# A change to a kernel

A Trainium2 kernel in raw Bass. Each change is traced through the code before it is run; then its result is given, and at the end why.

## The inputs

From the reference program:

~~~python
kernel_name = 'mk_gnn_resnorm_d2_gnn_r64_6d0bc6'
~~~

The reference program's inputs, by name, type and shape:

~~~text
x: float32 [100000, 64]
src: int32 [25000]
dst: int32 [25000]
edge_attr_32: float32 [25000, 32]
edge_weight: float32 [25000]
edge_weight_n2: float32 [25000]
L0_gnn_W: float32 [64, 64]
L0_gnn_b: float32 [64]
L0_gnn_deg_coeff: float32 [2]
L0_gnn_coeff_param: float32 [3]
L0_gnn_scale_param: float32 [1]
L1_gnn_We1: float32 [64, 160]
L1_gnn_be1: float32 [64]
L1_gnn_We2: float32 [64, 64]
L1_gnn_be2: float32 [64]
L1_gnn_Wn1: float32 [64, 128]
L1_gnn_bn1: float32 [64]
L1_gnn_Wn2: float32 [64, 64]
L1_gnn_bn2: float32 [64]
~~~

## The kernel

This version passes the check below. Parts that the changes do not touch are left out, as marked.

~~~python
import concourse.bass as bass
from concourse import mybir
from contextlib import ExitStack
F32 = mybir.dt.float32
I32 = mybir.dt.int32
BF16 = mybir.dt.bfloat16
ALU = mybir.AluOpType
ACT = mybir.ActivationFunctionType
AXX = mybir.AxisListType.X
class Chain:
    def __init__(self, eng, sem):
        self.eng, self.sem, self.n, self.passed = eng, sem, 0, 0
    def mark(self, ins):
        ins.then_inc(self.sem, 1)
        self.n += 1
        return self.n
    def need(self, n):
        self.eng.wait_ge(self.sem, self.passed + n)
        self.eng.nop(nofuse=True)
    def step(self, ins):
        self.need(self.mark(ins))
def wait(eng, sem, value):
    if isinstance(value, int) and value <= 0:
        return
    eng.wait_ge(sem, value)
    eng.nop(nofuse=True)
LAG, B_LAG = 5, 9
B_STEPS = 36
def over_groups(eng, groups, body, chain=None, per_pass=0, step=2, lag=LAG):
    passes = (groups - lag) // step
    assert lag + step * passes == groups and step % 2 == 0
    for i in range(lag):
        body(i, i % step, i // 2, i // step)
    n = chain.n if chain else 0
    with eng.Fori(0, passes) as k:
        if chain:
            chain.passed = k * per_pass
        for r in range(lag, lag + step):
            body(k * step + r, r % step, k * (step // 2) + r // 2, k + r // step)
    if chain:
        assert chain.n - n == per_pass, chain.n - n
        chain.n, chain.passed = n + passes * per_pass, 0
    for i in range(groups, groups + lag):
        body(i, i % step, i // 2, i // step)
def straight(groups, body, step, lag=LAG):
    for i in range(groups + lag):
        body(i, i % step, i // 2, i // step)
def gnn(nc, x, src, dst, edge_attr, edge_w, edge_w2, W, b, deg_coeff, coeff_param, scale_param,
        We1, be1, We2, be2, Wn1, bn1, Wn2, bn2, out):
    N, F = x.shape
    E, EF = edge_attr.shape
    P = 128
    T = -(-E // P)
    G = 4
    GROUPS = T // G
    assert T == GROUPS * G
    FULL = E // T
    REST = E - FULL * T
    assert FULL == P - 1
    R = 8
    CH = P * R
    CHUNKS = -(-N // CH)
    EARLY = 24
    MORE_STEPS = CHUNKS - EARLY + LAG
    STEPS = [tuple(range(i * MORE_STEPS // GROUPS, (i + 1) * MORE_STEPS // GROUPS)) if i < GROUPS
# ... lines 66 to 68 left out
    EPS_LN, EPS_SIM = 1e-5, 1e-8
    SPLIT, LOW = 65023.5, 255.5
    PAD_KEY = N + P - 1
    SKIP = 1 << 20
    C = 2 * P
    assert P * C >= T * P and T < C and T * P <= 1 << 15 and PAD_KEY < 2 * 65024
    FILLER = float(2.0 ** 127)
    META = EF + 2
    ROW = META + F
    PIECE, RING = 14, 9
    assert T % PIECE == 0
    ROUNDS = T // PIECE
    ZR = -(-(N + 2 * P) // (GROUPS * P)) * P
    sums_all = nc.dram_tensor("prop_sums", [GROUPS * ZR + T * P, F], F32, kind="Internal").ap()
    sums = sums_all[0:GROUPS * ZR, :]
    prop = nc.dram_tensor("prop_sorted", [T * P, F], F32, kind="Internal").ap()
    meta = nc.dram_tensor("edge_rows", [T * P, ROW], F32, kind="Internal").ap()
    ctx = ExitStack()
    with ctx:
        def sb(name, shape, dt=F32):
            return ctx.enter_context(nc.sbuf_tensor(name, shape, dt))
        def ps(name):
            return ctx.enter_context(nc.psum_tensor(name, [P, 512], F32))
        def sem(name):
            return ctx.enter_context(nc.semaphore(name))
        ident = sb("ident", [P, P])
        lane = sb("lane", [P, 1], I32)
        edge_no = sb("edge_no", [P, T], I32)
# ... lines 97 to 114 left out
        PARTS = (0, 32, 64)
# ... lines 116 to 147 left out
        AT = 9 * 2 * F
# ... lines 149 to 153 left out
        ZW = ZR // P * F
# ... lines 155 to 165 left out
        xt = [sb(f"xt{q}", [P, G * P]) for q in range(2)]
        wh = sb("wh", [P, G, 2 * F])
        wd = [sb(f"wd{q}", [P, G, F]) for q in range(2)]
        sq = sb("sq", [P, G, 2 * F])
        n2 = sb("n2", [P, G, 2])
        dot = [sb(f"dot{q}", [P, G]) for q in range(2)]
        sc1 = sb("sc1", [P, G])
        sc2 = sb("sc2", [P, G])
        msgl = sb("msgl", [P, G, 2 * F])
        links = sb("links", [F, G * P])
        run = [sb(f"run{q}", [F, G * P]) for q in range(2)]
        sm = [sb(f"sm{q}", [P, G, F]) for q in range(2)]
        carry = sb("carry", [F, 2])
        NE = 3 * G
        raw = sb("raw", [P, NE + 2 * R])
        rv = sb("rv", [P, NE + 2 * R])
        ry = sb("ry", [P, NE + 2 * R])
        rw = sb("rw", [P, NE + 2 * R])
        xd = sb("xd", [P, R * F])
        xdt = sb("xdt", [P, R * F])
        zd = [sb(f"zd{q}", [P, R * F]) for q in range(2)]
        sqd = sb("sqd", [P, R * F])
        x1d = [sb(f"x1d{q}", [P, R * F]) for q in range(2)]
        x1t = sb("x1t", [P, R * F])
        hd = sb("hd", [P, R * F])
        vd = [sb(f"vd{q}", [P, R * F]) for q in range(2)]
        sqv = sb("sqv", [P, R * F])
        od = sb("od", [P, R * F])
        pl = [a[:, :].rearrange("p (g f) -> p g f", g=G) for a in (xd, xdt)]
        x1e = sqd[:, :].rearrange("p (g f) -> p g f", g=G)
        ht = x1d[0][:, :]
        mores = [x1t[0:F, :], hd[0:F, :], od[0:F, :], links[:, :]]
        efg = vd[0][:, 0:P]
        eft = vd[1][:, 0:P]
        sqo = sqv[:, 0:G * F]
        pg = [xg[0][:, :, 0:F], xg[1][:, :, 0:F]] + [a[:, 0:G * F].rearrange("p (g f) -> p g f", g=G) for a in zd]
        res = [a[:, :, :] for a in sm] + [a[:, P:P + G * F].rearrange("p (g f) -> p g f", g=G) for a in vd]
        p_t, p_x, p_w, p_z, p_s, p_d, p_e, p_o = (ps(n) for n in
                                                  ("p_t", "p_x", "p_w", "p_z", "p_s", "p_d", "p_e", "p_o"))
        src_pad = sem("src_pad"); pads_set = sem("pads_set"); zero_set = sem("zero_set"); consts_set = sem("consts_set")
        src_in = sem("src_in"); edges_in = sem("edges_in"); params_in = sem("params_in")
        rows_in = sem("rows_in"); weights_in = sem("weights_in"); ef_in = sem("ef_in")
        sums_zero = sem("sums_zero"); base_set = sem("base_set"); row_set = sem("row_set"); dst_in = sem("dst_in")
        piece_x = [sem(f"piece_x{k}") for k in range(RING)]; piece_out = [sem(f"piece_out{k}") for k in range(RING)]
        wt_ps = sem("wt_ps"); wt_set = sem("wt_set"); weights_set = sem("weights_set")
        exps = sem("exps"); exp_in = sem("exp_in")
        order_set = sem("order_set"); order_ps = sem("order_ps"); order_read = sem("order_read")
        key_set = sem("key_set"); prev_set = sem("prev_set"); shifts_in = sem("shifts_in")
        at_set = sem("at_set"); flags_set = sem("flags_set")
        dve_chain = sem("dve_chain"); pool_chain = sem("pool_chain")
        xd_in = sem("xd_in"); xd_t = sem("xd_t"); xdt_set = sem("xdt_set"); zd_ps = sem("zd_ps")
        zd_set = sem("zd_set"); sqd_set = sem("sqd_set"); var1_set = sem("var1_set"); x1d_set = sem("x1d_set"); x1d_t = sem("x1d_t")
        x1t_set = sem("x1t_set"); hd_ps = sem("hd_ps"); hd_set = sem("hd_set"); od_ps = sem("od_ps")
        vd_set = sem("vd_set"); sqv_set = sem("sqv_set"); var2_set = sem("var2_set")
        od_set = sem("od_set"); od_out = sem("od_out")
        a_edge = sem("a_edge"); a_xg = [sem("a_xg0"), sem("a_xg1")]
        a_xt_ps = sem("a_xt_ps"); a_xt = sem("a_xt"); a_wh_ps = sem("a_wh_ps"); a_wh = sem("a_wh")
        a_y = sem("a_y"); a_dot = sem("a_dot"); a_n2 = sem("a_n2")
        a_link = sem("a_link"); a_msg = sem("a_msg"); a_msg_ps = sem("a_msg_ps"); a_links = sem("a_links")
        a_run = sem("a_run"); a_sum_ps = sem("a_sum_ps"); a_sum = sem("a_sum")
        a_acc = [sem("a_acc0"), sem("a_acc1")]; a_lin = [sem("a_lin0"), sem("a_lin1")]; a_chain = sem("a_chain")
        b_pl = [sem("b_pl0"), sem("b_pl1")]; b_pg = [sem(f"b_pg{k}") for k in range(4)]
        b_more = sem("b_more"); b_pl_ps = sem("b_pl_ps"); b_mores = sem("b_mores"); b_run = sem("b_run")
        b_sum_ps = sem("b_sum_ps"); b_v = sem("b_v"); b_sq = sem("b_sq"); b_var = sem("b_var"); b_var2 = sem("b_var2"); b_x1 = sem("b_x1")
        b_ef = sem("b_ef"); b_ef_ps = sem("b_ef_ps"); b_eft = sem("b_eft")
        b_xt_ps = sem("b_xt_ps"); b_xt = sem("b_xt"); b_h_ps = sem("b_h_ps"); b_h = sem("b_h")
        b_m_ps = sem("b_m_ps"); b_m = sem("b_m"); b_agg = sem("b_agg"); b_carry = sem("b_carry"); b_n_ps = sem("b_n_ps"); b_n = sem("b_n")
        b_o_ps = sem("b_o_ps"); b_sqo = sem("b_sqo"); b_out = sem("b_out")
        b_sct = [sem(f"b_sct{k}") for k in range(4)]; b_chain = sem("b_chain")
        def live(i):
            return not isinstance(i, int) or 0 <= i < GROUPS
        def alive(d):
            return not isinstance(d, int) or 0 <= d < CHUNKS
        def least(a, b):
            return min(a, b) if isinstance(a, int) else a
        def grp(i):
            return bass.ds(i * G, G)
        def back(i):
            return bass.ds(i * -G + (GROUPS - 1) * G, G)
        PIECES = ((0, FULL // 16 * 16, T), (FULL // 16 * 16, FULL, T), (FULL, P, REST))
        def load_edges(eng, to, of, done, w=1):
            for lo, hi, n in PIECES:
                of_rows = of[lo * T:lo * T + (hi - lo) * n]
                if w == 1:
                    of_rows = of_rows.rearrange("(p t) -> p t", t=n)
                else:
                    of_rows = of_rows.rearrange("(p t) f -> p (t f)", t=n)
                eng.dma_start(to[lo:hi, 0:n * w], of_rows).then_inc(done, 16)
        def row(a, n=P):
            return a.rearrange("(a f) -> a f", a=1).to_broadcast([n, a.shape[0]])
        def chunk(a, r0):
            return a[bass.ds(r0, CH), :].rearrange("(p r) f -> p (r f)", r=R)
        def chunk_no(k, c, lag):
            return EARLY + c - lag
        def chunk_row(d):
            return d * CH + (ROW0 - EARLY * CH) if not isinstance(d, int) or d >= EARLY else min(d * CH, ROW0 - CH)
        def early_steps():
            return [(0, s - EARLY) for s in range(EARLY)]
        def piece(n):
            return slice(n * PIECE, (n + 1) * PIECE)
        def flipped(a):
            n = a.shape[-1]
            assert a.ap[-1][0] == 1
            return bass.AP(a.tensor, a.offset + (n - 1), list(a.ap[:-1]) + [[-1, n]])
        N_ROWS, N_WEIGHT = 9, 14
        block = ctx.enter_context(nc.Block())
        @block.sync
        def _(sp):
            zeroed = []
            def zero_sums(pieces):
                for _ in range(min(pieces, GROUPS - len(zeroed))):
                    c = len(zeroed)
                    sp.dma_start(sums[c * ZR:(c + 1) * ZR, :].rearrange("(p r) f -> p (r f)", p=P), zero)\
                        .then_inc(sums_zero, 16)
                    zeroed.append(c)
# ... lines 281 to 298 left out
            assert len(rows) == N_ROWS
            for to, of in rows:
                sp.dma_start(to, of).then_inc(rows_in, 16)
            loads = [(stage[0:F, 0, 0:F], We1[:, F:P]), (stage[0:F, 0, F:P], We1[:, 0:F])]
            loads += [(stage[0:F, 1 + j, EF * j:EF * (j + 1)], We1[:, P:P + EF]) for j in range(G)]
# ... lines 304 to 307 left out
            assert len(loads) == N_WEIGHT
            for to, of in loads:
                sp.dma_start(to, of).then_inc(weights_in, 16)
            sp.wait_ge(zero_set, 3)
            def store_rows(n):
                k = n % RING
                sp.wait_ge(row_set, n + 1)
                sp.wait_ge(piece_x[k], 16 * PIECE * (n // RING + 1))
                sp.dma_start(meta.rearrange("(p t) w -> p t w", t=T)[:, piece(n), :], row_ring[k])\
                  .then_inc(piece_out[k], 16)
            def load(k, c):
                d = chunk_no(k, c, 0)
                if alive(d):
                    wait(sp, xd_t, d)
                    sp.dma_start(xd[:, :], chunk(x, chunk_row(d))).then_inc(xd_in, 16)
            LOADS_FIRST = (3, 6, 8, 11, 14, 16, 19, 21)
# ... lines 324 to 330 left out
            def body_a(i, r, h, k):
                q = r % 2
                steps = STEPS[i]
                load(k, steps[0])
                if live(i - 3):
                    wait(sp, a_sum, i - 3 + 1)
                    sp.dma_start(prop[bass.ds((i - 3) * (G * P), G * P), :].rearrange("(g p) f -> p g f", p=P),
                                 sm[1 - q][:, :, :]).then_inc(a_lin[1 - q], 16)
                if len(steps) > 1:
                    load(k, steps[1])
            def body_b(i, r, h, k):
                q = r % 2
                if live(i):
                    wait(sp, b_pl_ps, i - 1)
                    sp.dma_start(pl[q][:, :, 0:F],
                                 prop[bass.ds(i * -(G * P) + (GROUPS - 1) * (G * P), G * P), :]
                                 .rearrange("(g p) f -> p g f", p=P)).then_inc(b_pl[q], 16)
# ... lines 348 to 355 left out
        def _(pool):
# ... lines 357 to 372 left out
            nc.gpsimd.memset(zero, 0.0).then_inc(zero_set, 1)
            def gather(to, table, index, done):
                nc.gpsimd.indirect_dma_start(to, None, table, bass.IndirectOffsetOnAxis(ap=index, axis=0))\
                    .then_inc(done, 16)
            def scatter(table, index, of, done):
                nc.gpsimd.indirect_dma_start(table, bass.IndirectOffsetOnAxis(ap=index, axis=0), of, None)\
                    .then_inc(done, 16)
            def scatter_some(table, index, of, done):
                nc.gpsimd.indirect_dma_start(table, bass.IndirectOffsetOnAxis(ap=index, axis=0), of, None,
                                             bounds_check=N - 1, oob_is_err=False).then_inc(done, 16)
            def tiles(i):
                return range(i * G, (i + 1) * G)
# ... lines 385 to 430 left out
        def _(pe):
            mm, tr = nc.tensor.matmul, nc.tensor.transpose
            pe.wait_ge(consts_set, 2)
            for n in range(2 * 8 + 1):
                pe.wait_ge(order_set, 2 * n + 2)
                tr(p_d[:, 0:P], order[0][:, 0:P], ident[:, :])
                tr(p_d[:, P:C], order[0][:, P:C], ident[:, :]).then_inc(order_ps, 1)
                if n == 9:
                    pe.wait_ge(weights_in, 16 * N_WEIGHT)
                    for k in range(9):
                        w_last = tr((p_w, p_z, p_s)[k // 4][:, (k % 4) * P:(k % 4 + 1) * P], stage[:, k, :],
                                    ident[:, :])
                    w_last.then_inc(wt_ps, 1)
            pe.wait_ge(weights_set, 1)
            pe.wait_ge(wt_set, 1)
            pe.wait_ge(order_read, 1)
            def rows_in_psum(p, kind, n):
                mm(p[:, 0:n * F], ones_b[:, :], rows8[:, kind, 0:n, :].rearrange("a r f -> a (r f)"),
                   start=True, stop=False)
            def with_row(p, left, right, kind):
                rows_in_psum(p, kind, R)
                for k in range(4):
                    s = slice(k * P, (k + 1) * P)
                    last_mm = mm(p[:, s], left[:, s], right, start=False, stop=k == 3)
                return last_mm
            def dense_in(k, c):
                d = chunk_no(k, c, 0)
                if alive(d):
                    wait(pe, xd_in, d * 16 + 16)
                    wait(pe, xdt_set, d)
                    for j in range(4):
                        last_mm = tr(p_d[:, j * P:(j + 1) * P], xd[:, j * P:(j + 1) * P], ident[:, :])
                    last_mm.then_inc(xd_t, 1)
            def dense_z(k, c):
                d = chunk_no(k, c, 1)
                if alive(d):
                    wait(pe, xdt_set, d + 1)
                    wait(pe, zd_set, d)
                    with_row(p_e, xdt, z_w[:, :], ROW_Z).then_inc(zd_ps, 1)
            def dense_t(k, c):
                d = chunk_no(k, c, 3)
                if alive(d):
                    wait(pe, x1d_set, d + 1)
                    wait(pe, x1t_set, d)
                    of = x1d[(EARLY + c - 3) % 2]
                    for j in range(4):
                        last_mm = tr(p_x[:, j * P:(j + 1) * P], of[:, j * P:(j + 1) * P], ident[:, :])
                    last_mm.then_inc(x1d_t, 1)
            def dense_h(k, c):
                d = chunk_no(k, c, 3)
                if alive(d):
                    wait(pe, x1t_set, d + 1)
                    wait(pe, hd_set, d)
                    mm(p_t[:, :], wt[:, 7, :], x1t[:, :], start=True, stop=True).then_inc(hd_ps, 1)
            def dense_o(k, c):
                d = chunk_no(k, c, 3)
                if alive(d):
                    wait(pe, hd_set, d + 1)
                    wait(pe, vd_set, d)
                    with_row(p_o, hd, n2_w[:, :], ROW_N2).then_inc(od_ps, 1)
# ... lines 491 to 497 left out
            def body_a(i, r, h, k):
                q = r % 2
                steps = STEPS[i]
                if live(i):
# ... lines 502 to 504 left out
                    for j in range(G):
                        last_mm = tr(p_t[:, j * P:(j + 1) * P], xg[q][:, j, META:META + 2 * F], ident[:, :])
                    last_mm.then_inc(a_xt_ps, 1)
                wait(pe, a_y, least(i, GROUPS))
                dense_z(k, steps[0])
                if alive(chunk_no(k, steps[0], 3)):
                    wait(pe, a_run, least(i - 1, GROUPS))
                    wait(pe, a_links, least(i - 1, GROUPS))
                dense_t(k, steps[0])
                dense_in(k, steps[0])
                if alive(chunk_no(k, steps[0], 3)):
                    wait(pe, a_xt, least(i + 1, GROUPS))
                dense_h(k, steps[0])
                if live(i):
# ... lines 519 to 527 left out
                    last_mm.then_inc(a_wh_ps, 1)
                    wait(pe, zd_set, least(chunk_no(k, steps[0], 1) + 1, CHUNKS))
                    with_row(p_e, xt[0], z_w[:, :], ROW_Z).then_inc(a_wh_ps, 1)
                dense_o(k, steps[0])
                if len(steps) > 1:
                    wait(pe, a_y, least(i + 1, GROUPS))
                    dense_z(k, steps[1])
                    dense_t(k, steps[1])
                    dense_in(k, steps[1])
                    if alive(chunk_no(k, steps[1], 3)):
                        wait(pe, a_xt, least(i + 1, GROUPS))
                    dense_h(k, steps[1])
                if live(i - 2):
                    wait(pe, a_run, i - 2 + 1)
                    wait(pe, a_sum, i - 2)
                    for j in range(G):
                        last_mm = mm(p_s[:, (G + j) * F:(G + j + 1) * F], run[q][:, j * P:(j + 1) * P], centre[:, :],
                                     start=True, stop=True)
                    last_mm.then_inc(a_sum_ps, 1)
                if live(i - 1):
                    wait(pe, a_msg, i - 1 + 1)
                    wait(pe, a_link, i - 1 + 1)
                    wait(pe, x1t_set, least(chunk_no(k, steps[-1], 3) + 1, CHUNKS))
                    for j in range(G):
                        last_mm = tr(p_x[:, j * P:(j + 1) * P], msgl[:, j, :], ident[:, :])
                    last_mm.then_inc(a_msg_ps, 1)
                if len(steps) > 1:
                    dense_o(k, steps[1])
            def body_b(i, r, h, k):
                q = r % 2
                if live(i):
                    wait(pe, b_pl[q], (h + 1) * 16)
                    wait(pe, b_more, i + 1)
                    wait(pe, b_mores, i)
                    wait(pe, b_run, i)
                    for j in range(G):
                        last_mm = tr(p_x[:, j * P:(j + 1) * P], pl[q][:, j, :], ident[:, :])
                    last_mm.then_inc(b_pl_ps, 1)
                if live(i - 2):
                    wait(pe, b_xt, i - 2 + 1)
                    wait(pe, b_eft, i - 2 + 1)
                    wait(pe, b_h, i - 2)
                    mm(p_w[:, :], wt[:, 0, :], xt[q][:, :], start=True, stop=False)
                    for j in range(G):
                        last_mm = mm(p_w[:, j * P:(j + 1) * P], wt[:, 1 + j, :], eft, start=False, stop=j == G - 1)
                    last_mm.then_inc(b_h_ps, 1)
                if live(i - 3):
                    wait(pe, b_agg, i - 3 + 1)
                    wait(pe, b_n, i - 3)
                    mm(p_e[:, :], wt[:, 6, :], xt[1 - q][:, :], start=True, stop=True).then_inc(b_n_ps, 1)
                if live(i):
                    wait(pe, b_run, i + 1)
                    wait(pe, b_v, i)
                    for j in range(G):
                        last_mm = tr(p_s[:, j * F:(j + 1) * F], run[q][:, j * P:(j + 1) * P], ident[0:F, 0:F])
                    last_mm.then_inc(b_sum_ps, 1)
                if live(i - 2):
                    wait(pe, b_h, i - 2 + 1)
                    wait(pe, b_agg, i - 2)
                    mm(p_z[:, :], wt[:, 5, :], ht, start=True, stop=True).then_inc(b_m_ps, 1)
                if live(i - 1):
                    wait(pe, b_x1, i)
                    wait(pe, b_xt, i - 1)
                    for j in range(G):
                        last_mm = tr(p_t[:, j * P:(j + 1) * P], x1e[:, j, :], ident[:, :])
                    last_mm.then_inc(b_xt_ps, 1)
                    wait(pe, b_ef, i)
                    wait(pe, b_eft, i - 1)
                    tr(p_d[:, 0:P], efg, ident[:, :]).then_inc(b_ef_ps, 1)
                if live(i - 3):
                    wait(pe, b_n, i - 3 + 1)
                    wait(pe, b_out, i - 3)
                    rows_in_psum(p_o, ROW_N2, G)
                    for j in range(G):
                        last_mm = mm(p_o[:, j * F:(j + 1) * F], xt[1 - q][:, j * P:(j + 1) * P], n2x[:, :], start=False,
                                     stop=j == G - 1)
                    last_mm.then_inc(b_o_ps, 1)
            straight(GROUPS, body_a, 4)
            over_groups(pe, GROUPS, body_b, step=4, lag=B_LAG)
        @block.scalar
        def _(act):
            A = nc.scalar.activation
            act.wait_ge(exp_in, 1)
            A(par_work[:, 0:4], par_work[:, 0:4], ACT.Exp)
            A(tmp_a, tmp_a, ACT.Exp).then_inc(exps, 1)
            act.wait_ge(exps, 1)
            A(par_work[:, 3:4], par_work[:, 3:4], ACT.Ln, bias=1.0)
            A(tmp_a, tmp_a, ACT.Ln, bias=1.0).then_inc(exps, 1)
            act.wait_ge(exps, 2)
            A(warm[:, :], par_work[0:1, 3:4], ACT.Silu)
            act.wait_ge(dst_in, 48)
            act.wait_ge(ef_in, 48)
            act.wait_ge(base_set, 1)
            def edge_part(n):
                k = n % RING
                wait(act, piece_out[k], 16 * (n // RING))
                nc.scalar.copy(row_ring[k][:, :, 0:EF], ef_st.rearrange("p (t f) -> p t f", f=EF)[:, piece(n), :])
                nc.scalar.copy(row_ring[k][:, :, EF], base[:, piece(n)])
                nc.scalar.copy(row_ring[k][:, :, EF + 1].bitcast(I32), dst_i[:, piece(n)]).then_inc(row_set, 1)
            for n in range(RING):
                edge_part(n)
            act.wait_ge(wt_ps, 1)
            nc.scalar.copy(wt[:, 0:4, :].rearrange("p k f -> p (k f)"), p_w[:, :])
            nc.scalar.copy(wt[:, 4:8, :].rearrange("p k f -> p (k f)"), p_z[:, :])
            nc.scalar.copy(wt[:, 8, :], p_s[:, 0:P]).then_inc(wt_set, 1)
            act.wait_ge(key_set, 1)
            act.wait_ge(prev_set, 1)
# ... lines 635 to 641 left out
            def dense_xt(k, c):
                d = chunk_no(k, c, 0)
                if alive(d):
                    wait(act, xd_t, d + 1)
                    wait(act, zd_ps, d)
                    nc.scalar.copy(xdt[:, :], p_d[:, :]).then_inc(xdt_set, 1)
            def dense_sq(k, c):
                d = chunk_no(k, c, 1)
                if alive(d):
                    wait(act, zd_ps, d + 1)
                    wait(act, var1_set, d)
                    A(sqd[:, :], p_e[:, :], ACT.Square).then_inc(sqd_set, 1)
                    wait(act, x1d_set, d - 1)
                    nc.scalar.copy(zd[(EARLY + c - 1) % 2][:, :], p_e[:, :]).then_inc(zd_set, 1)
            def dense_x1t(k, c):
                d = chunk_no(k, c, 3)
                if alive(d):
                    wait(act, x1d_t, d + 1)
                    wait(act, hd_ps, d)
                    nc.scalar.copy(x1t[:, :], p_x[:, :]).then_inc(x1t_set, 1)
            def dense_silu(k, c):
                d = chunk_no(k, c, 3)
                if alive(d):
                    wait(act, hd_ps, d + 1)
                    wait(act, od_ps, d)
                    A(hd[:, :], p_t[:, :], ACT.Silu, bias=bn1_col[:, :]).then_inc(hd_set, 1)
            def dense_sqv(k, c):
                d = chunk_no(k, c, 4)
                if alive(d):
                    wait(act, vd_set, d + 1)
                    wait(act, var2_set, d)
                    A(sqv[:, :], vd[(EARLY + c - 4) % 2][:, :], ACT.Square).then_inc(sqv_set, 1)
            def store(k, c):
                d = chunk_no(k, c, 5)
                if alive(d):
                    wait(act, od_set, d + 1)
                    wait(act, od_out, d * 16)
                    act.dma_start(chunk(out, chunk_row(d)), od[:, :]).then_inc(od_out, 16)
# ... lines 680 to 690 left out
            def body_a(i, r, h, k):
                q = r % 2
                steps = STEPS[i]
                if live(i):
                    wait(act, a_xt_ps, i + 1)
                    wait(act, a_wh_ps, i * 2)
                    nc.scalar.copy(xt[0][:, :], p_t[:, :]).then_inc(a_xt, 1)
                    wait(act, a_xg[q], (h + 1) * (32 * G))
                    nc.scalar.copy(edge[:, grp(i), :], xg[q][:, :, 0:EF + 1])
                    nc.scalar.copy(dst_at[:, grp(i)], xg[q][:, :, EF + 1].bitcast(I32)).then_inc(a_edge, 1)
                dense_sq(k, steps[0])
                dense_x1t(k, steps[0])
                if live(i - 1):
                    wait(act, a_msg_ps, i - 1)
                    nc.scalar.copy(msgl[:, :, F:2 * F],
                                   link[:, grp(i - 1)].unsqueeze(2).to_broadcast([P, G, F])).then_inc(a_link, 1)
                dense_sqv(k, steps[0])
                dense_silu(k, steps[0])
                if live(i):
# ... lines 710 to 712 left out
                    wait(act, a_msg, i - 1)
                    nc.scalar.copy(wd[q][:, :, :], p_w[:, :].rearrange("p (g f) -> p g f", g=G)[:, :, 0:F])\
                        .then_inc(a_wh, 1)
                dense_xt(k, steps[0])
                store(k, steps[0])
                if live(i):
                    wait(act, a_wh_ps, i * 2 + 2)
                    nc.scalar.copy(y_all[:, grp(i), :].rearrange("p g f -> p (g f)"), p_e[:, :]).then_inc(a_y, 1)
                if len(steps) > 1:
                    dense_sq(k, steps[1])
                    dense_x1t(k, steps[1])
                    dense_silu(k, steps[1])
                if live(i - 1):
                    wait(act, a_msg_ps, i - 1 + 1)
                    wait(act, a_run, i - 1)
                    nc.scalar.copy(links[:, :], p_x[F:P, :]).then_inc(a_links, 1)
                if len(steps) > 1:
                    dense_sqv(k, steps[1])
                    dense_xt(k, steps[1])
                    store(k, steps[1])
            def flags(i, q):
                if live(i):
                    wait(act, b_pl_ps, i - 1)
                    nc.scalar.copy(pl[q][:, :, F:2 * F],
                                   more_too[:, bass.ds(i * -G + GROUPS * G, G)].unsqueeze(2).to_broadcast([P, G, F]))\
                        .then_inc(b_more, 1)
            def body_b(i, r, h, k):
                q = r % 2
                if isinstance(i, int) and i == 0:
                    flags(0, 0)
                if isinstance(i, int) and i == 2:
                    act.wait_ge(od_out, 16 * CHUNKS)
                    act.wait_ge(a_run, GROUPS)
                if live(i):
                    wait(act, b_pl_ps, i + 1)
                    wait(act, b_agg, i - 3)
                    nc.scalar.copy(mores[r], p_x[F:P, :]).then_inc(b_mores, 1)
                if not isinstance(i, int) or i + 1 < GROUPS:
                    flags(i + 1, 1 - q)
                if live(i - 2):
                    wait(act, b_h_ps, i - 2 + 1)
                    wait(act, b_m_ps, i - 2)
                    A(ht, p_w[:, :], ACT.Silu, bias=be1_col[:, :]).then_inc(b_h, 1)
                if live(i - 3):
                    wait(act, b_n_ps, i - 3 + 1)
                    wait(act, b_carry, i - 3 + 1)
                    A(xt[1 - q][0:F, :], p_e[0:F, :], ACT.Silu, bias=bn1_col[0:F, :]).then_inc(b_n, 1)
                if live(i):
                    wait(act, b_v, i + 1)
                    wait(act, b_var, i)
                    A(sq[:, :, :], wh[:, :, :], ACT.Square).then_inc(b_sq, 1)
                if live(i - 1):
                    wait(act, b_ef_ps, i)
                    wait(act, b_h_ps, i - 1)
                    nc.scalar.copy(eft, p_d[:, 0:P]).then_inc(b_eft, 1)
                if live(i):
                    wait(act, b_ef_ps, i)
                    nc.scalar.copy(efg.rearrange("p (g f) -> p g f", g=G), edge[:, back(i), 0:EF]).then_inc(b_ef, 1)
                if live(i - 2):
                    wait(act, b_m_ps, i - 2 + 1)
                    A(p_z[0:F, :], p_z[0:F, :], ACT.Silu, bias=be2_col[:, :]).then_inc(b_m, 1)
                if live(i - 3):
                    wait(act, b_o_ps, i - 3 + 1)
                    wait(act, b_var2, i - 3)
                    A(sqo, p_o[:, 0:G * F], ACT.Square).then_inc(b_sqo, 1)
                if live(i - 1):
                    wait(act, b_xt_ps, i)
                    wait(act, b_o_ps, i - 3 + 1)
                    nc.scalar.copy(xt[1 - q][:, :], p_t[:, :]).then_inc(b_xt, 1)
            straight(GROUPS, body_a, 4)
            act.wait_ge(xd_in, 16 * CHUNKS)
            act.wait_ge(zd_ps, CHUNKS)
            act.wait_ge(od_ps, CHUNKS)
            act.wait_ge(od_set, CHUNKS)
            over_groups(act, GROUPS, body_b, step=4, lag=B_LAG)
        @block.vector
        def _(dve):
            V = nc.vector
            TT, TS, STT, TTS = V.tensor_tensor, V.tensor_scalar, V.scalar_tensor_tensor, V.tensor_tensor_scan
            ch = Chain(dve, dve_chain)
            V.memset(src_i[96:P, :], PAD_KEY).then_inc(src_pad, 1)
            ch.step(V.memset(order[0][:, T:C], FILLER))
            dve.wait_ge(consts_set, 1)
            for k in range(7):
                t = ch.mark(TS(bits[:, k:k + 1], lane[:, :], k, 1, ALU.logical_shift_right, ALU.bitwise_and))
            ch.need(t)
            ch.step(TS(signs[:, :], bits[:, :], -2.0, 1.0, ALU.mult, ALU.add))
            ch.mark(TT(turn[:, 0:6], signs[:, 0:6], signs[:, 1:7], ALU.mult))
# ... lines 801 to 804 left out
            ch.step(TS(low, src_f, SPLIT, None, ALU.subtract))
            ch.step(STT(low, low, -1.0, low, ALU.mult, ALU.max))
            ch.step(TS(low.bitcast(I32), low, LOW, None, ALU.add))
            ch.mark(TS(sgn, sgn, 1.0, signs[:, 0:1], ALU.add, ALU.mult))
# ... lines 809 to 812 left out
            def pairs(a, bit):
                v = a.rearrange("p (a two b) -> p a two b", two=2, b=1 << bit)
                return v[:, :, 0, :], v[:, :, 1, :]
            def mirrored(a, bit):
                low_half, high_half = pairs(a, bit)
                return low_half, flipped(high_half)
            at = [0, 0]
            def compare(split, bit, done=None):
                lo, hi = split(order[at[0]], bit)
                at[0] = 1 - at[0]
                lo_to, hi_to = split(order[at[0]], bit)
                lower, higher = TT(lo_to, lo, hi, ALU.min), TT(hi_to, lo, hi, ALU.max)
                if done:
                    lower.then_inc(done, 1)
                    higher.then_inc(done, 1)
                else:
                    ch.mark(lower)
                    ch.step(higher)
            def turned(steps):
                at[1] += 1
                dve.wait_ge(order_ps, at[1])
                at[0] = steps % 2
                ch.step(V.tensor_copy(order[at[0]], p_d[:, 0:C]))
            def stage_of_columns(bits_of, split=pairs):
                for bit in bits_of:
                    compare(split if bit == bits_of[0] else pairs, bit)
# ... lines 839 to 851 left out
            dve.wait_ge(exps, 2)
            ch.step(STT(tmp_b, ew2, 0.0, tmp_a, ALU.max, ALU.add))
            ch.mark(TT(base, tmp_b, ew, ALU.mult))
            ch.step(TT(dst_f, src_f, dst_f, ALU.not_equal))
# ... lines 856 to 869 left out
            dve.wait_ge(order_ps, at[1] + 1)
            V.tensor_copy(val, p_d[:, 0:T + 1]).then_inc(order_read, 1)
            dve.wait_ge(order_read, 1)
            ch.mark(TS(tag.bitcast(I32), val.bitcast(I32), 1, 16, ALU.logical_shift_left, ALU.logical_shift_right))
# ... lines 874 to 876 left out
            ch.step(TS(tag, tag.bitcast(I32), LOW, None, ALU.subtract))
            ch.step(STT(tag, flip, 1.0, tag, ALU.add, ALU.mult))
            TS(key[:, :], tag, SPLIT, None, ALU.add).then_inc(key_set, 1)
            V.memset(key_prev[0:1, 0:1], -1.0).then_inc(prev_set, 1)
            dve.wait_ge(key_set, 1)
            TS(src_at[:, :], key[:, 0:T], float(N - 1), None, ALU.min).then_inc(at_set, 1)
            ch.step(STT(par_work[:, 6:7], par[:, 3:4], 0.0, par_work[:, 3:4], ALU.max, ALU.add))
            ch.step(V.tensor_reduce(par_work[:, 5:6], par_work[:, 0:3], AXX, ALU.add))
            ch.step(V.reciprocal(par_work[:, 7:8], par_work[:, 5:6]))
# ... lines 886 to 895 left out
            for _, of, mean in centred:
                t = ch.mark(V.tensor_reduce(mean, of[:, :], AXX, ALU.add))
            ch.need(t)
            for _, _, mean in centred:
                t = ch.mark(TS(mean, mean, 1.0 / F, None, ALU.mult))
            ch.need(t)
            for to, of, mean in centred:
                ch.mark(TS(to[:, :], of[:, :], mean, None, ALU.subtract))
            ch.step(TT(w2z[:, :], ident[:, 0:F], ident[:, F:P], ALU.add))
            ch.mark(TS(zrow[:, :], brow_c[:, :], cs[:, 2:3], None, ALU.mult))
# ... lines 906 to 940 left out
            ch.step(TT(sum_at[:, :], key_prev[:, :], key[:, 0:T], ALU.add))
            STT(out_at[:, :], link[:, :], float(SKIP), key[:, 0:T], ALU.mult, ALU.add).then_inc(flags_set, 1)
            dve.wait_ge(flags_set, 1)
            def r8(a):
                return a[:, :].rearrange("p (r f) -> p r f", f=F)
            V1, V2 = slice(NE, NE + R), slice(NE + R, NE + 2 * R)
            def bc(a, n):
                return a.unsqueeze(2).to_broadcast([P, a.shape[1], n])
            def halves(a):
                return a.rearrange("p g (h f) -> p (g h) f", f=F)
            def rsqrt_step(ch, k, n, to):
                if k:
                    ch.need(ch.root)
                y, v, w = ry[:, 0:n], rv[:, 0:n], rw[:, 0:n]
                if k == 0:
                    ins = TS(y.bitcast(I32), v.bitcast(I32), -0.5, float(0x5F3759DF), ALU.mult, ALU.add)
                elif k in (1, 5):
                    ins = TT(w, y, y, ALU.mult)
                elif k == 2:
                    ins = TT(w, w, v, ALU.mult)
                elif k == 3:
                    ins = STT(w, w, -3.3344078063964844, w, ALU.add, ALU.mult)
                elif k == 4:
                    ins = STT(y, w, 4.997385501861572, y, ALU.add, ALU.mult)
                elif k == 6:
                    ins = STT(w, w, -0.02647693082690239, v, ALU.mult, ALU.mult)
                else:
                    ins = STT(to[:, 0:n], w, 0.5632793307304382, y, ALU.add, ALU.mult)
                ch.root = ch.mark(ins)
            ROOT_STEPS = 8
            def variances(ch, cols):
                return ch.mark(TS(rv[:, cols], raw[:, cols], 1.0 / F, EPS_LN, ALU.mult, ALU.add))
            roots_at, factor = p_z, p_z[:, 2 * NE + 2 * R:2 * NE + 2 * R + G]
            def dense_x1(k, c):
                d = chunk_no(k, c, 2)
                if alive(d):
                    wait(dve, zd_set, d + 1)
                    wait(dve, vd_set, d - 1)
                    TT(r8(x1d[(EARLY + c) % 2]), r8(zd[(EARLY + c) % 2]), bc(roots_at[:, V1], F), ALU.mult).then_inc(x1d_set, 1)
            def dense_out(k, c):
                d = chunk_no(k, c, 5)
                if alive(d):
                    wait(dve, od_out, d * 16)
                    TT(r8(od), r8(vd[(EARLY + c - 5) % 2]), bc(roots_at[:, V2], F), ALU.mult).then_inc(od_set, 1)
            def dense_v(k, c):
                d = chunk_no(k, c, 4)
                if alive(d):
                    wait(dve, od_ps, d + 1)
                    wait(dve, od_set, d - 1)
                    TT(vd[(EARLY + c) % 2][:, :], p_o[:, :], x1d[(EARLY + c) % 2][:, :], ALU.add).then_inc(vd_set, 1)
            def dense_var1(k, c):
                d = chunk_no(k, c, 1)
                if alive(d):
                    wait(dve, sqd_set, d + 1)
                    V.tensor_reduce(raw[:, V1], r8(sqd), AXX, ALU.add).then_inc(var1_set, 1)
            def dense_var2(k, c):
                d = chunk_no(k, c, 4)
                if alive(d):
                    wait(dve, sqv_set, d + 1)
                    V.tensor_reduce(raw[:, V2], r8(sqv), AXX, ALU.add).then_inc(var2_set, 1)
# ... lines 1001 to 1003 left out
            def begin_roots(k, c):
                wait(dve, var1_set, least(chunk_no(k, c, 2) + 1, CHUNKS))
                wait(dve, var2_set, least(chunk_no(k, c, 5) + 1, CHUNKS))
                ch.need(variances(ch, slice(NE, NE + 2 * R)))
            for k, c in early_steps():
                if alive(chunk_no(k, c, 2)) or alive(chunk_no(k, c, 5)):
                    begin_roots(k, c)
                    for n in range(ROOT_STEPS):
                        rsqrt_step(ch, n, NE + 2 * R, roots_at)
                        if n == 0:
                            dense_v(k, c)
                        if n == 4:
                            dense_var1(k, c)
                        if n == 6:
                            dense_var2(k, c)
                    ch.need(ch.root)
                else:
                    dense_var1(k, c)
# ... lines 1022 to 1024 left out
            def body_a(i, r, h, k):
# ... lines 1026 to 1029 left out
                if roots:
                    begin_roots(k, steps[0])
                    for n in range(ROOT_STEPS):
                        rsqrt_step(ch, n, NE + 2 * R, roots_at)
                        if n == 2:
                            dense_v(k, steps[0])
                    ch.need(ch.root)
                if old:
                    t = ch.mark(TT(dot[1 - q][:, :], dot[1 - q][:, :], roots_at[:, 0:G], ALU.mult))
                dense_x1(k, steps[0])
                if old:
                    ch.need(t)
                    ch.mark(TS(sc1[:, :], dot[1 - q][:, :], 0.0, cs[:, 0:1], ALU.max, ALU.mult))
                    t = ch.mark(TS(sc2[:, :], dot[1 - q][:, :], 0.0, cs[:, 1:2], ALU.min, ALU.mult))
                dense_out(k, steps[0])
                if old:
                    ch.need(t)
                    t = ch.mark(TT(sc1[:, :], sc1[:, :], sc2[:, :], ALU.add))
                dense_var2(k, steps[0])
                if old:
                    ch.need(t)
                    wait(dve, a_edge, i)
                    t = ch.mark(TT(factor, sc1[:, :], edge[:, grp(i - 1), EF], ALU.mult))
                dense_var1(k, steps[0])
                if old:
                    ch.need(t)
                    wait(dve, a_wh, i)
                    wait(dve, a_msg_ps, i - 1)
                    TT(msgl[:, :, 0:F], wd[1 - q][:, :, :], bc(factor, F), ALU.mult).then_inc(a_msg, 1)
                two = len(steps) > 1
                roots = two and (alive(chunk_no(k, steps[-1], 2)) or alive(chunk_no(k, steps[-1], 5)))
                if roots:
                    begin_roots(k, steps[1])
                if live(i):
                    wait(dve, a_wh, i + 1)
                    for j in range(G):
                        STT(wh[:, j, F:2 * F], p_w[:, j * P + F:(j + 1) * P], 1.0, wd[q][:, j, :], ALU.mult, ALU.mult,
                            accum_out=dot[q][:, j:j + 1]).then_inc(a_dot, 1)
                if roots:
                    for n in range(ROOT_STEPS):
                        rsqrt_step(ch, n, NE + 2 * R, roots_at)
                        if n == 2:
                            dense_v(k, steps[1])
                        if n == 5 and live(i):
                            V.tensor_reduce(n2[:, :, :].rearrange("p g h -> p (g h)"), halves(sq[:, :, :]), AXX, ALU.add)\
                                .then_inc(a_n2, 1)
                    ch.need(ch.root)
                if two:
                    dense_x1(k, steps[1])
                    dense_out(k, steps[1])
                if not roots and live(i):
                    V.tensor_reduce(n2[:, :, :].rearrange("p g h -> p (g h)"), halves(sq[:, :, :]), AXX, ALU.add)\
                        .then_inc(a_n2, 1)
                if live(i):
# ... lines 1084 to 1092 left out
                if live(i):
                    ch.need(t)
                    t = ch.mark(TS(rv[:, 0:G], sc2[:, :], EPS_SIM ** 2, None, ALU.max))
                if two:
                    dense_var2(k, steps[1])
                    dense_var1(k, steps[1])
                if live(i - 2):
                    wait(dve, a_sum_ps, i - 2 + 1)
                    wait(dve, a_acc[q], (h - 1) * (16 * G))
                    wait(dve, a_lin[q], (h - 1) * 16)
                    TT(sm[q][:, :, :], p_s[:, G * F:2 * G * F].rearrange("p (g f) -> p g f", f=F),
                       bc(last[:, grp(i - 2)], F), ALU.mult).then_inc(a_sum, 1)
                if live(i):
                    ch.need(t)
            straight(GROUPS, body_a, 4)
            dve.wait_ge(a_run, GROUPS)
            ch = Chain(dve, b_chain)
            def body_b(i, r, h, k):
                q = r % 2
                roots = live(i - 1) or live(i - 4)
                if live(i - 1):
                    wait(dve, b_sq, i)
                    V.tensor_reduce(raw[:, 0:2 * G], halves(sq[:, :, :]), AXX, ALU.add).then_inc(b_var, 1)
                if live(i - 4):
                    wait(dve, b_sqo, i - 4 + 1)
                    V.tensor_reduce(raw[:, 2 * G:NE], sqo.rearrange("p (g f) -> p g f", f=F), AXX, ALU.add)\
                        .then_inc(b_var2, 1)
                if roots:
                    wait(dve, b_var, least(i, GROUPS))
                    wait(dve, b_var2, least(i - 3, GROUPS))
                    ch.need(variances(ch, slice(0, NE)))
                    rsqrt_step(ch, 0, NE, ry)
                if live(i - 3):
                    wait(dve, b_m, i - 3 + 1)
                    TTS(flipped(xt[1 - q][0:F, :]), flipped(mores[(r + 1) % 4]), flipped(p_z[0:F, :]), carry[:, q:q + 1],
                        ALU.mult, ALU.add).then_inc(b_agg, 1)
                if roots:
                    rsqrt_step(ch, 1, NE, ry)
                    rsqrt_step(ch, 2, NE, ry)
                if live(i - 3):
                    wait(dve, b_agg, i - 3 + 1)
                    V.tensor_copy(carry[:, 1 - q:2 - q], xt[1 - q][0:F, 0:1]).then_inc(b_carry, 1)
                if roots:
                    rsqrt_step(ch, 3, NE, ry)
                if live(i):
                    wait(dve, b_mores, i + 1)
                    wait(dve, b_sum_ps, i - 1)
                    TTS(flipped(run[q][:, :]), flipped(mores[r]), flipped(p_x[0:F, :]),
                        0.0 if isinstance(i, int) and i == 0 else run[1 - q][:, 0:1], ALU.mult, ALU.add)\
                        .then_inc(b_run, 1)
                if roots:
                    for n in range(4, ROOT_STEPS):
                        rsqrt_step(ch, n, NE, ry)
                    ch.need(ch.root)
                if live(i - 1):
                    wait(dve, b_xt_ps, i - 1)
                    TT(halves(x1e), halves(wh[:, :, :]), bc(ry[:, 0:2 * G], F), ALU.mult).then_inc(b_x1, 1)
                if live(i - 4):
                    wait(dve, b_sct[r], (k - 1) * (16 * G))
                    TT(res[r], p_o[:, 0:G * F].rearrange("p (g f) -> p g f", f=F),
                       bc(ry[:, 2 * G:NE], F), ALU.mult).then_inc(b_out, 1)
                if live(i):
                    wait(dve, b_x1, i)
                    wait(dve, b_sum_ps, i + 1)
                    TT(wh[:, :, F:2 * F], p_s[:, 0:G * F].rearrange("p (g f) -> p g f", f=F),
                       y_all[:, back(i), F:2 * F], ALU.add)
                    wait(dve, b_pg[r], (k + 1) * (16 * G))
                    TT(wh[:, :, 0:F], pg[r], y_all[:, back(i), 0:F], ALU.add).then_inc(b_v, 1)
            over_groups(dve, GROUPS, body_b, ch, B_STEPS, step=4, lag=B_LAG)
_INS = ['x', 'src', 'dst', 'edge_attr_32', 'edge_weight', 'edge_weight_n2', 'L0_gnn_W', 'L0_gnn_b',
        'L0_gnn_deg_coeff', 'L0_gnn_coeff_param', 'L0_gnn_scale_param', 'L1_gnn_We1', 'L1_gnn_be1', 'L1_gnn_We2',
        'L1_gnn_be2', 'L1_gnn_Wn1', 'L1_gnn_bn1', 'L1_gnn_Wn2', 'L1_gnn_bn2']
_OUTS = [((100000, 64), 'float32')]
def kernel(**inputs):
    import numpy as _np
    import concourse.bacc as _bacc
    from concourse import mybir as _mybir
    from concourse.bass_utils import run_bass_kernel_spmd as _run
    nc = _bacc.Bacc("TRN2", target_bir_lowering=False, num_devices=1)
    arrays, args = {}, []
    for name in _INS:
        a = _np.ascontiguousarray(inputs[name])
        arrays[f"in_{name}_dram"] = a
        args.append(nc.dram_tensor(f"in_{name}_dram", a.shape, _mybir.dt.from_np(a.dtype), kind="ExternalInput").ap())
    for i, (shape, dtype) in enumerate(_OUTS):
        dt = _mybir.dt.from_np(_np.dtype(dtype))
        args.append(nc.dram_tensor(f"out_{i}_dram", shape, dt, kind="ExternalOutput").ap())
    gnn(nc, *args)
    r = _run(nc, [arrays], core_ids=[0])
    return r.results[0]["out_0_dram"]
~~~

## The check

Each version is built for the chip and then run in the instruction-level simulator with its race detector on. The run must end, and the outputs must be finite and agree with the reference within bounds. A version can fail by a data race, a semaphore race, a deadlock, NaN or inf, wrong values, a read of memory that it has not written, or a refusal by the build. The simulator fills memory that was never written with NaN and refuses most reads of bytes that still belong to an earlier tile.

## Change 1, to the kernel above

~~~diff
--- before.py
+++ after.py
@@ -25,7 +25,7 @@
     eng.wait_ge(sem, value)
     eng.nop(nofuse=True)
 LAG, B_LAG = 5, 9
-B_STEPS = 36
+B_STEPS = 40
 def over_groups(eng, groups, body, chain=None, per_pass=0, step=2, lag=LAG):
     passes = (groups - lag) // step
     assert lag + step * passes == groups and step % 2 == 0
@@ -202,6 +202,7 @@
         res = [a[:, :, :] for a in sm] + [a[:, P:P + G * F].rearrange("p (g f) -> p g f", g=G) for a in vd]
         p_t, p_x, p_w, p_z, p_s, p_d, p_e, p_o = (ps(n) for n in
                                                   ("p_t", "p_x", "p_w", "p_z", "p_s", "p_d", "p_e", "p_o"))
+        p_ef = p_s[:, G * F:G * F + P]
         src_pad = sem("src_pad"); pads_set = sem("pads_set"); zero_set = sem("zero_set"); consts_set = sem("consts_set")
         src_in = sem("src_in"); edges_in = sem("edges_in"); params_in = sem("params_in")
         rows_in = sem("rows_in"); weights_in = sem("weights_in"); ef_in = sem("ef_in")
@@ -593,7 +594,7 @@
                     last_mm.then_inc(b_xt_ps, 1)
                     wait(pe, b_ef, i)
                     wait(pe, b_eft, i - 1)
-                    tr(p_d[:, 0:P], efg, ident[:, :]).then_inc(b_ef_ps, 1)
+                    tr(p_ef, efg, ident[:, :]).then_inc(b_ef_ps, 1)
                 if live(i - 3):
                     wait(pe, b_n, i - 3 + 1)
                     wait(pe, b_out, i - 3)
@@ -764,7 +765,7 @@
                 if live(i - 1):
                     wait(act, b_ef_ps, i)
                     wait(act, b_h_ps, i - 1)
-                    nc.scalar.copy(eft, p_d[:, 0:P]).then_inc(b_eft, 1)
+                    nc.scalar.copy(eft, p_ef).then_inc(b_eft, 1)
                 if live(i):
                     wait(act, b_ef_ps, i)
                     nc.scalar.copy(efg.rearrange("p (g f) -> p g f", g=G), edge[:, back(i), 0:EF]).then_inc(b_ef, 1)
@@ -1141,12 +1142,16 @@
                         0.0 if isinstance(i, int) and i == 0 else run[1 - q][:, 0:1], ALU.mult, ALU.add)\
                         .then_inc(b_run, 1)
                 if roots:
-                    for n in range(4, ROOT_STEPS):
+                    for n in range(4, ROOT_STEPS - 1):
                         rsqrt_step(ch, n, NE, ry)
+                    ch.need(ch.root)
+                    for to, cols in ((p_d, slice(0, 2 * G)), (ry, slice(2 * G, NE))):
+                        ch.root = ch.mark(STT(to[:, cols], rw[:, cols], 0.5632793307304382, ry[:, cols], ALU.add,
+                                              ALU.mult))
                     ch.need(ch.root)
                 if live(i - 1):
                     wait(dve, b_xt_ps, i - 1)
-                    TT(halves(x1e), halves(wh[:, :, :]), bc(ry[:, 0:2 * G], F), ALU.mult).then_inc(b_x1, 1)
+                    TT(halves(x1e), halves(wh[:, :, :]), bc(p_d[:, 0:2 * G], F), ALU.mult).then_inc(b_x1, 1)
                 if live(i - 4):
                     wait(dve, b_sct[r], (k - 1) * (16 * G))
                     TT(res[r], p_o[:, 0:G * F].rearrange("p (g f) -> p g f", f=F),
~~~

### Trace

1. Hunks in order.
 - `B_STEPS` goes from 36 to 40, the per-pass count of the `b_chain` semaphore.
 - `p_ef = p_s[:, G * F:G * F + P]` is new: columns 256..383 of the bank `p_s`.
 - PE: the edge-feature transpose writes `p_ef` instead of `p_d[:, 0:P]`, with the same waits and the same `b_ef_ps`.
 - ACT: the `eft` copy reads `p_ef` instead of `p_d[:, 0:P]`, with the same waits and the same `b_eft`.
 - DVE: root step 7 is split into two STTs. Columns 0..7 go to `p_d`, columns 8..11 to `ry`.
 - DVE: the `x1e` product takes its factor from `p_d[:, 0:2 * G]`.

2. `B_STEPS`. One `body_b` with `roots` true makes one mark in `variances`, one for step 0, two for steps 1 and 2, one for step 3, three for steps 4, 5 and 6, and two in the new loop. That is 1+1+2+1+3+2 = 10. A pass holds `step=4` bodies with loop-valued `i`, for which `live` returns true, so 40. The assert `chain.n - n == per_pass` holds. The prologue is 9 bodies, outside the count, and `groups - lag` divisibility is unchanged.

3. Do the new STTs read finished inputs? Step 6 writes `rw[:, 0:12]` and sets `ch.root`. Then `ch.need(ch.root)` precedes both STTs, as step 7's own `if k: ch.need(ch.root)` did. The two STTs write different places, and the second reads `ry[:, 8:12]` in place. `ch.root` ends at the second mark, and `ch.need` waits for a count that includes both increments. The consumers of `p_d[:, 0:8]` and `ry[:, 8:12]` therefore see finished values. The arithmetic is the same expression with the same constant.

4. Operand rules. The first STT writes fp32 to PSUM from two SBUF inputs. The TT takes `wh` from SBUF and one PSUM tensor, which stays within the Trainium skill's PSUM page limit of one PSUM tensor input per VectorE instruction. `p_ef` ends at column 384 of 512, and its 128 fp32 columns stay in one bank. The transpose input `efg` and the identity are unchanged.

5. `p_d` when phase B begins: can the first DVE write, in body 1, meet the last phase A use? The last `dense_xt` on ACT reads `p_d` and increments `xdt_set`. PE's last `dense_z` waits `xdt_set` for `d + 1` before `zd_ps`. ACT waits `act.wait_ge(zd_ps, CHUNKS)` before phase B, and DVE body 0 waits `b_mores` 1, which ACT increments after that. So `p_d` is quiet, and no printed phase B line of PE or ACT now touches it. That closes `p_d`.

6. `p_s` in phase B, list of accesses. PE body i: four transposes to `p_s[:, 0:256]`, then `b_sum_ps` becomes i+1. PE body i later: `tr(p_ef, ...)`. ACT body i: copy from `p_ef`. DVE body i: `TT(wh[:, :, F:2 * F], p_s[:, 0:G * F]..., ALU.add)`, whose completion is covered by `b_v` i+1. Three engines now use one bank, over all 128 partitions.

7. ACT read against DVE read. In ACT body i, `wait(act, b_v, i + 1)` stands before the `eft` copy while `live(i)`, so DVE's body i read is over. DVE's next read, in body i+1, needs `b_sum_ps` i+2. Before that, in the same PE body i+1, the `b_h_ps` block waits `b_eft` (i+1)-2+1 = i, which is the count ACT body i's copy reaches. That pair is ordered in both directions. The same wait orders ACT's read before PE's body i+1 sum transposes.

8. PE write of `p_ef` against the DVE read of `p_s` in the same body. Is there a wait between them? Take i=1.
 - PE body 1: waits `b_run` 2 and `b_v` 1, transposes into `p_s[:, 0:256]`, `b_sum_ps` = 2. Then waits `b_x1` 1 and `b_xt` 0, four transposes into `p_t`; then `wait(pe, b_ef, i)` = 1 and `wait(pe, b_eft, i - 1)` = 0; then the write to `p_ef`.
 - DVE body 1: `b_run` 2, finish roots, TT into `x1e` giving `b_x1` = 1, `wait(dve, b_x1, i)` = 1, `wait(dve, b_sum_ps, i + 1)` = 2, then the TT that reads `p_s`.
 `b_ef` reaches 1 in ACT body 0, whose earlier `wait(act, b_v, i + 1)` asks only `b_v` 1, the read of body 0. Nothing PE waits for before `tr(p_ef)` needs `b_v` 2. In the other direction DVE waits `b_sum_ps` 2, incremented before the `p_ef` transpose, and not `b_ef_ps`. Both instructions are released by the same `b_x1` = 1.

9. A middle body, i=12 with r=0. PE asks `b_x1` 12, `b_xt` 11, `b_ef` 12, `b_eft` 11; all ACT counts come from body 11 or before, which vouch only for `b_v` 12. DVE's read of `p_s` is covered by `b_v` 13. DVE first does the `res` TT of 256 elements (after `b_sct`, whose Pool lines are left out), while PE does four `p_t` transposes, so the two arrive at `p_s` at about the same time. A Pool semaphore cannot help here unless Pool knew the `p_ef` transpose complete, directly or through another engine; at i=1 the `res` block with its `b_sct` wait is absent, so the gap exists with printed lines only.
 At the last live body, i=GROUPS-1, the picture is the same. At i=GROUPS, DVE has no `p_s` read and the transpose is alone.

10. Does that matter when the columns are disjoint (256..383 against 0..255)? The Trainium skill's PSUM page says two engines on one bank and 32-partition quadrant at the same time raise `PSUM_COLLISION`, disjoint columns included, and that guarding must be by bank and quadrant. Before the change the transpose went to `p_d`, which DVE did not touch in phase B. Other shared banks show the care needed: `p_o` is read by DVE only after `b_sqo`, and rewritten by PE only after `b_out`. The `p_s` pair has no such guard.

11. Remaining places. Deadlock: no new wait across engines was added, only `b_chain` waits of DVE on itself, for marks it has already made, and step 2's count holds. Accumulation bits: transposes into `p_s` do not accumulate, so data in columns 0..255 is not altered by the `p_ef` write. Values would be right where no collision occurs.

12. Weighing. Count, arithmetic, operands and `p_d` ownership hold. The fault is the unordered pair on bank `p_s`: PE's `tr(p_ef, ...)` and DVE's read of `p_s[:, 0:G * F]`, first possible in body 1 and repeated in every live body after it. The forecast is a PSUM bank conflict reported as a data race; the only doubt is whether the detector treats disjoint columns of a bank as a conflict.

Verdict before the run: it fails with a data race (chance of passing: 12 in 100).

### Result

The version failed with a data race.

~~~text
PsumBankConflict: PSUM bank conflict (core 0): PE WRITE(p_s) and the earlier DVE READ(p_s) both use PSUM bank 4, partitions 0-31, and nothing orders them: the earlier instruction is DVE instruction #2533 and engine PE is only synchronized with DVE instructions through #2532.
Prior Instruction I-25947 : DVE TensorTensor out=[dt.float32@wh_set+64:[[512, 128], [128, 4], [1, 64]]] in=[dt.float32@p_s_set:[[512, 128], [1, 256]], dt.float32@y_all_set+24128:[[25088, 128], [128, 4], [1, 64]]] op=AluOpType.add 
Current Instruction I-11637 :  PE Matmult out=[dt.float32@p_s_set+256:[[512, 128], [1, 128]]] in=[dt.float32@ident_set:[[128, 128], [1, 128]], dt.float32@vd0_set:[[512, 128], [1, 128]]] start_tensor_calc=True stop_tensor_calc=True is_transpose=True tile_size=(128, 128) tile_position=(0, 0)  update:S[b_ef_ps]++1
~~~

## Trying a fix

Step 8 found this fault. In the message, PE's write is `tr(p_ef, ...)` at `p_s` offset 256. DVE #2533 is the TT that reads `p_s` columns 0..255. PE is synchronized only through #2532, so it needs `b_v` at `i + 1`.

~~~diff
--- before.py
+++ after.py
@@ -595,4 +595,5 @@
                     wait(pe, b_ef, i)
                     wait(pe, b_eft, i - 1)
+                    wait(pe, b_v, least(i + 1, GROUPS))
                     tr(p_ef, efg, ident[:, :]).then_inc(b_ef_ps, 1)
                 if live(i - 3):
~~~

`b_v` at `i + 1` covers DVE's `p_s` read of the same body, and `least` caps the count at body GROUPS. The new risk is a deadlock. DVE reaches that count with `b_sum_ps` at `i + 1`, which PE raises earlier in the body, and with ACT counts that need no `b_ef_ps` of this body. The Pool lines behind `b_pg` and `b_sct` are left out, but likely do not wait for this transpose. A pass is likely. Chance of passing: 90 in 100.

The patched version passed the check.

The run confirms that the added `b_v` wait orders the pair and brings no deadlock in the simulator; the patched version was not run on a chip. It cures the fault and keeps the whole change. Given up is the transpose's overlap with both of DVE's `wh` additions, the second of which waits for `b_pg`. The forecast's remark about Pool was a guess at left-out lines. The printed lines show no second place.

## Why change 1 failed

The rule is bank × quadrant, from the Trainium skill's PSUM page: two engines may not access one bank and quadrant at the same time, whichever columns they use. Before the change the transpose went to `p_d`, which DVE left alone in phase B.

A chip is exposed too: by that page, overlapping accesses raise `PSUM_COLLISION` (status 1004) and the reader mostly gets wrong data. Not run there.

The trace in hindsight. The forecast was right, for the right cause. Step 8 decided it and holds, with i=1. Recounted: marks 1+1+2+1+3+2 = 10 per body, 40 per pass; step 7's `b_eft` (i+1)-2+1 = i; step 9's counts 12, 11, 12, 11 and `b_v` 12. In step 9, PE also takes `b_h` 11 from ACT body 12, but ACT raises it before its `b_v` 13 wait, so the gap stays. Step 9 mentions left-out Pool lines without resting on them. The first result settles step 12's doubt: disjoint columns of one bank count as a conflict.

To carry over. When a PSUM result moves into spare columns of another bank, list every engine using that bank and find, for each pair of different engines on a shared quadrant, waits that order their accesses in both directions, directly or through another engine; disjoint columns protect nothing.
